# A change to a kernel

A Trainium2 kernel in Tile for eight cores. Each change is traced through the code before it is run; then its result is given, and at the end why.

## The inputs

From the reference program:

~~~python
kernel_name = 'mk_decoder_preln_d1_seqx_r4_ddf99a'
~~~

The reference program's inputs, by name, type and shape, before any split over the cores:

~~~text
x: bfloat16 [16, 256, 256]
ctx_1024: bfloat16 [16, 256, 256]
L0_attn_w_qkv: bfloat16 [256, 768]
L0_attn_w_out: bfloat16 [256, 256]
L0_xattn_igate_kernel: bfloat16 [768, 4]
L0_xattn_igate_bias: bfloat16 [4]
L0_xattn_fgate_kernel: bfloat16 [768, 4]
L0_xattn_fgate_bias: bfloat16 [4]
L0_xattn_outnorm_scale: bfloat16 [256]
L0_ffn_centroids: bfloat16 [16, 256]
L0_ffn_expert_biases: bfloat16 [16]
L0_ffn_Wr: bfloat16 [16, 256, 256]
L0_ffn_br: bfloat16 [16, 256]
L0_ffn_Ws: bfloat16 [2, 256, 256]
L0_ffn_bs: bfloat16 [2, 256]
~~~

## The kernel

This version passes the check below. Parts that the changes do not touch are left out, as marked.

~~~python
import ml_dtypes
import numpy as np
import concourse.bass as bass
import concourse.tile as tile
from concourse import mybir
F32 = mybir.dt.float32
BF16 = mybir.dt.bfloat16
ALU = mybir.AluOpType
ACT = mybir.ActivationFunctionType
AX = mybir.AxisListType
P = 128
BIG = 1.0e30
# ... lines 13 to 20 left out
def _tables():
# ... lines 22 to 24 left out
    st = np.repeat(np.sin(freqs), 2, axis=1)
    st[:, 0::2] *= -1.0
    cs = np.tile(np.concatenate([ct.T, st.T], axis=0), (4, 1))
    i = np.arange(128)
    ntri = np.where(i[:, None] <= i[None, :], -1.0, 0.0)
# ... lines 30 to 33 left out
    mtr = np.where(i[None, :] >= i[:, None], 0.0, -BIG)
    hcol = np.zeros((128, 4), np.float32)
    for h in range(4):
        for j in range(2):
            hcol[32 * j + h, h] = 1.0
    cenb = ident - (i[:, None] // 64 == i[None, :] // 64) / 64.0
    ca = np.concatenate([ident, perm], axis=1).astype(ml_dtypes.bfloat16)
    cb = np.concatenate([mnat, mnat, mtr, mtr, cenb, ntri, -np.ones((128, 128)), hcol], axis=1).astype(ml_dtypes.bfloat16)
    return cs.astype(np.float32), nid, ca, cb
def kernel(tc, ins, outs):
    nc = tc.nc
    x, ctx = ins["x"], ins["ctx_1024"]
    wqkv, wout = ins["L0_attn_w_qkv"], ins["L0_attn_w_out"]
    wig, big_, wfg, bfg = (ins["L0_xattn_igate_kernel"], ins["L0_xattn_igate_bias"], ins["L0_xattn_fgate_kernel"], ins["L0_xattn_fgate_bias"])
    osc = ins["L0_xattn_outnorm_scale"]
    cen, eb = ins["L0_ffn_centroids"], ins["L0_ffn_expert_biases"]
    Wr, br, Ws, bs = ins["L0_ffn_Wr"], ins["L0_ffn_br"], ins["L0_ffn_Ws"], ins["L0_ffn_bs"]
    out = outs[0]
    V, S, G, T = nc.vector, nc.scalar, nc.gpsimd, nc.tensor
    cs_np, nid_np, ca_np, cb_np = _tables()
    d_cs = nc.inline_tensor(cs_np, name="c_cs")
# ... lines 55 to 74 stand in the diff
        wq_sb = C.tile([P, 2, 768], BF16, name="wq_sb")
        nc.scalar.dma_start(out=wq_sb[:], in_=wqkv.rearrange("(c p) n -> p c n", p=P))
        ca = C.tile([P, 256], BF16, name="ca")
        nc.sync.dma_start(out=ca[:], in_=d_ca[:])
        S.preload_act_table_set("natural_log_exp_and_others")
        cst = C.tile([P, 256], F32, name="cst")
        nc.sync.dma_start(out=cst[:], in_=d_cs[:])
        nc.sync.dma_start(out=x_sb[:, 2:4, :], in_=xv[:, 2:4, :])
        wr_sb = C.tile([P, 2, 2, 256], BF16, name="wr_sb")
        nc.sync.dma_start(out=wr_sb[:], in_=Wr.rearrange("e (c p) d -> p e c d", p=P))
        ctx_sb = C.tile([P, 4, 256], BF16, name="ctx_sb")
        nc.sync.dma_start(out=ctx_sb[:], in_=ctx.rearrange("b (t p) d -> p (b t) d", p=P))
        cb = C.tile([P, 900], BF16, name="cb")
        nc.sync.dma_start(out=cb[:], in_=d_cb[:])
        wo_sb = C.tile([P, 2, 256], BF16, name="wo_sb")
        nc.sync.dma_start(out=wo_sb[:], in_=wout.rearrange("(c p) n -> p c n", p=P))
        nid4 = C.tile([4, 4], F32, name="nid4")
        nc.sync.dma_start(out=nid4[:], in_=d_nid[:])
        wg_sb = C.tile([P, 6, 2, 4], BF16, name="wg_sb")
        nc.sync.dma_start(out=wg_sb[:, :, 0, :], in_=wfg.rearrange("(c p) n -> p c n", p=P))
        nc.sync.dma_start(out=wg_sb[:, :, 1, :], in_=wig.rearrange("(c p) n -> p c n", p=P))
        gbrow = C.tile([1, 8], BF16, name="gbrow")
        nc.sync.dma_start(out=gbrow[:, 0:4], in_=bfg.rearrange("(o h) -> o h", o=1))
        nc.sync.dma_start(out=gbrow[:, 4:8], in_=big_.rearrange("(o h) -> o h", o=1))
# ... lines 99 to 114 left out
        ntri2, ntri, nones = cb[:, 640:896], cb[:, 640:768], cb[:, 768:896]
# ... lines 116 to 119 left out
        ones_row = C.tile([1, 256], BF16, name="ones_row")
        G.memset(ones_row[:], 1.0)
        half_row = C.tile([2, 128], BF16, name="half_row")
        G.memset(half_row[:], 0.5)
        onesf = C.tile([4, 256], F32, name="onesf")
        G.memset(onesf[:], 1.0)
# ... lines 126 to 128 left out
        ones_col = C.tile([P, 1], BF16, name="ones_col")
        V.memset(ones_col[:], 1.0)
        mrs = []
        for b in range(2):
            mr = C.tile([P, 256], BF16, name=f"mr{b}")
            G.memset(mr[:].bitcast(F32), 0.0)
            mrs.append(mr)
        gb2 = C.tile([1, 2, 8], BF16, name="gb2")
        junk = C.tile([P, 512], BF16, name="junk")
        V.memset(junk[:].bitcast(F32), 0.0)
        def warm(n, cols=512):
            pw = mm_tile([P, 512])
# ... lines 141 to 148 left out
        for t in range(4):
            m = C.tile([P, 8], F32, name=f"m2f{t}")
            G.memset(m[:], 3.0e38)
            m2f.append(m)
        def rstd_of(src_tiles, n, tag):
            mv = W.tile([P, n, 2], F32, name=f"mv{tag}", tag=f"mv{tag}")
            sts = []
            for s in src_tiles:
                st = W.tile([P, 6], F32, name="bnst", tag="bnst", bufs=4)
                V.bn_stats(out=st[:], in_=s)
                sts.append(st)
            for i, st in enumerate(sts):
                V.bn_aggr(out=mv[:, i, :], in_=st[:])
            ln = W.tile([P, n], F32, name=f"ln{tag}", tag=f"ln{tag}")
            S.activation(out=ln[:], in_=mv[:, :, 1], func=ACT.Ln, bias=eps[:])
            rs = W.tile([P, n], F32, name=f"rs{tag}", tag=f"rs{tag}")
            S.activation(out=rs[:], in_=ln[:], func=ACT.Exp, scale=-0.5)
# ... lines 166 to 168 left out
        def wprep(e):
            pt = tr_tile([P, 2, 256])
            for dc in range(2):
                for oc in range(2):
                    T.transpose(pt[:, dc, oc * 128 : oc * 128 + 128], wr_sb[:, e, oc, dc * 128 : dc * 128 + 128], ident)
            V.tensor_copy(out=wrt_my[:, e, :, :], in_=pt[:])
            if e == 0:
                return
            with tc.collective(replica_groups=[list(range(8))], shared_outs=[wrt[:]], sems=1) as cc:
                (recv,) = cc.sems
                inc = cc.remote_dma_broadcast_einops(
                    wrt[:], wrt_my[:].rearrange("p e c o -> p (e c o)"), remote_sem=recv, repeat="R p f -> S p R f"
                )
                cc.wait_inc(recv, inc, acquire=[wrt[:]])
        wpad = C.tile([P, 2, 32, 32], BF16, name="wpad")
        wqh = wq_sb[:, :, 0:512].rearrange("p c (h d) -> p c h d", d=16)
        def pad_weights(hs, copy):
            copy(out=wpad[:, :, hs, 0:16], in_=wqh[:, :, hs, :])
            for r in range(2):
                copy(out=wpad[:, :, hs, 16 + r : 32 : 2], in_=wqh[:, :, hs, 1 - r : 16 : 2])
# ... lines 189 to 194 left out
        ctxT = C.tile([P, 2, 512], BF16, name="ctxT")
        wsT = C.tile([P, 2, 256], BF16, name="wsT")
        cenT = C.tile([P, 2, 16], BF16, name="cenT")
        wg8 = C.tile([P, 4, 8], BF16, name="wg8")
        def front_stats(b):
            return rstd_of([x_sb[:, t, :] for t in (2 * b, 2 * b + 1)], 2, "a")
        def normed(src, b, mv_rs):
            mv, rs = mv_rs
            xns = []
            for i in range(2):
                xn = W.tile([P, 256], BF16, name="xn", tag="xn", bufs=4)
                V.tensor_scalar(out=xn[:], in0=src[:, 2 * b + i, :], scalar1=mv[:, i, 0:1], scalar2=rs[:, i : i + 1], op0=ALU.subtract, op1=ALU.mult)
                xns.append(xn)
            return xns
        def front_tr(b, xns, copy):
# ... lines 210 to 213 left out
            copy(out=xnT[:, :, b * 256 : b * 256 + 256], in_=pt[:])
        qcss = [C.tile([P, 4, 256], BF16, name=f"qcs{b}") for b in range(2)]
        def front_qk(b, g2, side):
            csb = cst[:].unsqueeze(1).to_broadcast([P, 2, 256])
            gs = slice(2 * g2, 2 * g2 + 2)
            hb, dst = ((0, qcss[b][:, gs, :]), (16, kT[:, b, gs, :]))[side]
            pp = mm_tile([P, 2, 256])
# ... lines 221 to 230 left out
            V.tensor_tensor(out=dst, in0=pp[:], in1=csb, op=ALU.mult)
        def front_perm(b, g2, copy):
            pr = mm_tile([P, 2, 256])
            for k in range(2):
                T.matmul(pr[:, k, :], lhsT=perm, rhs=qcss[b][:, 2 * g2 + k, :], start=True, stop=True)
            copy(out=qT1[:, b, 2 * g2 : 2 * g2 + 2, :], in_=pr[:])
        def front_v(b):
            pv = mm_tile([P, 2, 256])
# ... lines 239 to 242 left out
            for i in range(2):
                S.copy(out=vaug[:, b, :, i, :, 0:16], in_=pv[:, i, :].rearrange("p (g h d) -> p g h d", g=4, h=4))
        def scores(PA, b, s_):
            g, jp = divmod(s_, 2)
            ps = PA.tile([P, 2, 512], F32, name="sc", tag="sc", bufs=2)
            for jj in range(WARM_S):
                T.matmul(ps[:, jj, 384:512], lhsT=junk[:, 0:128], rhs=junk[:, 0:128], start=True, stop=True)
            for jj in range(2):
                j = 2 * jp + jj
                r = slice(32 * j, 32 * j + 32)
                T.matmul(ps[:, jj, 0:256], lhsT=kT[r, b, g, 0:128], rhs=qT1[r, b, g, :], start=True, stop=True)
                T.matmul(ps[:, jj, 256:384], lhsT=kT[r, b, g, 128:256], rhs=qT1[r, b, g, 128:256], start=True, stop=True)
            return ps
        def probs(ps):
            pT = W.tile([P, 2, 512], BF16, name="pT", tag="pT", bufs=4)
            S.activation(out=pT[:, :, 0:384], in_=ps[:, :, 0:384], func=ACT.Exp, scale=0.25)
# ... lines 259 to 262 left out
        on = C.tile([P, 2, 2, 2, 2, 64], BF16, name="on")
        oaccs = {}
        def pv_step(b, s_, pT):
            if s_ % 4 == 0:
                oaccs[b] = mm_tile([P, 2, 2, 4, 17])
            oacc = oaccs[b]
            g, jp = divmod(s_, 2)
            g2 = g % 2
            for jj in range(2):
                h = 2 * jp + jj
                T.matmul(oacc[:, 0, g2, h, :], lhsT=pT[:, jj, 0:128], rhs=vaug[:, b, g, 0, h, :], start=True, stop=True)
                T.matmul(oacc[:, 1, g2, h, :], lhsT=pT[:, jj, 128:256], rhs=vaug[:, b, g, 0, h, :], start=True, stop=False)
                T.matmul(oacc[:, 1, g2, h, :], lhsT=pT[:, jj, 256:384], rhs=vaug[:, b, g, 1, h, :], start=False, stop=True)
            if s_ % 4 == 3:
                ov = oacc[:].rearrange("p i g h d -> p (i g h) d")
                ri = ria[:, b, s_ // 4, :]
                V.reciprocal(out=ri, in_=ov[:, :, 16])
                V.tensor_tensor(
                    out=on[:, b, s_ // 4].rearrange("p i g (h d) -> p (i g h) d", d=16),
                    in0=ov[:, :, 0:16],
                    in1=ri.unsqueeze(2).to_broadcast([P, 16, 16]),
                    op=ALU.mult,
                )
        oTs = {}
        def out_tr(b, i, copy):
# ... lines 288 to 290 left out
            oTs[b, i] = W.tile([P, 2, 128], BF16, name="oT", tag="oT", bufs=4)
            copy(out=oTs[b, i][:], in_=pt[:])
        def out_proj(b, i):
            t = 2 * b + i
            pa = mm_tile([P, 256])
# ... lines 296 to 298 left out
        def redo(b):
# ... lines 300 to 302 left out
            onr = W.tile([P, 2, 2, 2, 64], BF16, name="onr", tag="onr", bufs=1)
            of = onr[:].rearrange("p c g i f -> p (c g i f)")
            with tc.For_i(0, 4, 1) as ig:
                qc = W.tile([P, 256], BF16, name="qc", tag="qc", bufs=1)
                V.tensor_copy(out=qc[:], in_=qf[:, bass.ds(ig * 256 + b * 1024, 256)])
                kc = W.tile([P, 256], BF16, name="kc", tag="kc", bufs=1)
                V.tensor_copy(out=kc[:], in_=kf[:, bass.ds(ig * 256 + b * 1024, 256)])
                va = W.tile([P, 2, 4, 17], BF16, name="va", tag="va", bufs=1)
                V.tensor_copy(out=va[:].rearrange("p i h d -> p (i h d)"), in_=vf[:, bass.ds(ig * 136 + b * 544, 136)])
                bk = mm_tile([P, 512])
                oacc = bk[:, 256:392].rearrange("p (i h d) -> p i h d", i=2, h=4)
                for h in range(4):
                    r = slice(32 * h, 32 * h + 32)
                    sn = W.tile([P, 512], F32, name="sn", tag="sn", bufs=1)
# ... lines 317 to 322 left out
                    nm = W.tile([P, 2], F32, name="nmr", tag="nmr", bufs=1)
                    V.tensor_reduce(out=nm[:, 0:1], in_=sn[:, 0:128], axis=AX.X, op=ALU.max, negate=True)
                    V.tensor_reduce(out=nm[:, 1:2], in_=sn[:, 128:384], axis=AX.X, op=ALU.max, negate=True)
                    V.tensor_scalar(out=nm[:], in0=nm[:], scalar1=0.25, scalar2=None, op0=ALU.mult)
                    pb = W.tile([P, 384], BF16, name="pb", tag="pb", bufs=1)
                    S.activation(out=pb[:, 0:128], in_=sn[:, 0:128], func=ACT.Exp, scale=0.25, bias=nm[:, 0:1])
                    S.activation(out=pb[:, 128:384], in_=sn[:, 128:384], func=ACT.Exp, scale=0.25, bias=nm[:, 1:2])
                    pt = tr_tile([P, 384])
                    for k in range(3):
                        T.transpose(pt[:, 128 * k : 128 * k + 128], pb[:, 128 * k : 128 * k + 128], ident)
                    pT = W.tile([P, 384], BF16, name="pTr", tag="pTr", bufs=1)
                    V.tensor_copy(out=pT[:], in_=pt[:])
                    v0, v1 = va[:, 0, h, :], va[:, 1, h, :]
                    T.matmul(oacc[:, 0, h, :], lhsT=pT[:, 0:128], rhs=v0, start=True, stop=True)
                    T.matmul(oacc[:, 1, h, :], lhsT=pT[:, 128:256], rhs=v0, start=True, stop=False)
                    T.matmul(oacc[:, 1, h, :], lhsT=pT[:, 256:384], rhs=v1, start=False, stop=True)
                ov = oacc.rearrange("p i h d -> p (i h) d")
                ri = W.tile([P, 8], F32, name="rir", tag="rir", bufs=1)
                V.reciprocal(out=ri[:], in_=ov[:, :, 16])
                V.tensor_tensor(
                    out=of[:, bass.ds(ig * 128, 128)].rearrange("p (h d) -> p h d", d=16),
                    in0=ov[:, :, 0:16],
                    in1=ri[:].unsqueeze(2).to_broadcast([P, 8, 16]),
                    op=ALU.mult,
                )
            for c in range(2):
                V.tensor_copy(out=on[:, b, c], in_=onr[:, c].rearrange("p g i f -> p i g f"))
            for i in range(2):
                out_tr(b, i, V.tensor_copy)
                out_proj(b, i)
            mlstm_tr(b, normed(x1, b, mlstm_stats(b)))
# ... lines 354 to 361 stand in the diff
            mx = W.tile([P, 2], BF16, name="mx", tag="mx")
            rr = ria[:, b].rearrange("p c h -> p (c h)")
            V.tensor_reduce(out=mx[:, 0:1], in_=rr, axis=AX.X, op=ALU.max)
            V.tensor_reduce(out=mx[:, 1:2], in_=rr, axis=AX.X, op=ALU.min)
            pm = tr_tile([1, 2, 128])
            for k in range(2):
                T.transpose(pm[:, k, :], mx[:, k : k + 1], ident)
            m2 = W.tile([1, 2], F32, name="m2", tag="m2")
            V.tensor_reduce(out=m2[:, 0:1], in_=pm[:, 0, :], axis=AX.X, op=ALU.max)
            V.tensor_reduce(out=m2[:, 1:2], in_=pm[:, 1, :], axis=AX.X, op=ALU.min)
            lo = W.tile([1, 1], F32, name="lo", tag="lo")
            V.tensor_scalar(out=lo[:], in0=m2[:, 1:2], scalar1=1e-25, scalar2=None, op0=ALU.is_lt)
            fl = W.tile([1, 1], mybir.dt.int32, name="fl", tag="fl")
            V.scalar_tensor_tensor(out=fl[:], in0=m2[:, 0:1], scalar=1e15, in1=lo[:], op0=ALU.is_gt, op1=ALU.max)
            return fl
        def prep_ctxT(b):
            pt = tr_tile([P, 2, 256])
            for i in range(2):
                for c in range(2):
                    T.transpose(pt[:, c, i * 128 : i * 128 + 128], ctx_sb[:, 2 * b + i, c * 128 : c * 128 + 128], ident)
            V.tensor_copy(out=ctxT[:, :, b * 256 : b * 256 + 256], in_=pt[:])
        def prep_vc(b, copy):
            pv = mm_tile([P, 2, 256])
            for i in range(2):
                for c in range(2):
                    tk = slice((2 * b + i) * 128, (2 * b + i) * 128 + 128)
                    T.matmul(pv[:, i, c * 128 : c * 128 + 128], lhsT=ctxT[:, c, tk], rhs=cenb, start=True, stop=True)
            copy(out=vc[:, 2 * b : 2 * b + 2, :, :], in_=pv[:].rearrange("p i (h d) -> p i h d", d=64))
        def prep_gw():
            wgv = wg_sb[:].rearrange("p c g h -> p c (g h)")
            G.tensor_scalar(out=wg8[:, 0:2], in0=wgv[:, 0:2], scalar1=8.0, scalar2=None, op0=ALU.mult)
            G.tensor_tensor(out=wg8[:, 2:4], in0=wgv[:, 2:4], in1=wgv[:, 4:6], op=ALU.add)
            G.tensor_copy(out=gb2[:], in_=gbrow[:].unsqueeze(1).to_broadcast([1, 2, 8]))
            G.tensor_tensor(out=wsm[:], in0=ws_sb[:, 0], in1=ws_sb[:, 1], op=ALU.add)
        wsm = C.tile([P, 2, 256], BF16, name="wsm")
        def prep_b():
            po = mm_tile([P, 256])
            T.matmul(po[:], lhsT=ones_row[:, 0:128], rhs=osc_row[:], start=True, stop=True)
            V.tensor_copy(out=oscb[:], in_=po[:])
            pt = tr_tile([P, 2, 256])
            for dc in range(2):
                for oc in range(2):
                    T.transpose(pt[:, dc, oc * 128 : oc * 128 + 128], wsm[:, oc, dc * 128 : dc * 128 + 128], ident)
            V.tensor_scalar(out=wsT[:], in0=pt[:], scalar1=0.5, scalar2=None, op0=ALU.mult)
            pt = tr_tile([P, 2, 16])
            for c in range(2):
                T.transpose(pt[:, c, :], cen_sb[:, c * 128 : c * 128 + 128], ident[0:16, 0:16])
            V.tensor_copy(out=cenT[:], in_=pt[:])
        qTs = [C.tile([P, 2, 256], BF16, name=f"mq{b}") for b in range(2)]
        def mlstm_stats(b):
            return rstd_of([x1[:, t, :] for t in (2 * b, 2 * b + 1)], 2, "b")
        def mlstm_tr(b, xns, dve=False):
            pt = tr_tile([P, 2, 256])
            for i in range(2):
                for c in range(2):
                    T.transpose(pt[:, c, i * 128 : i * 128 + 128], xns[i][:, c * 128 : c * 128 + 128], ident)
            if dve:
                V.tensor_scalar(out=qTs[b][:], in0=pt[:], scalar1=0.125, scalar2=None, op0=ALU.mult)
# ... lines 420 to 437 stand in the diff
            for i in range(2):
# ... lines 439 to 445 stand in the diff
            S.activation(out=ex[:], in_=fp, func=ACT.Abs)
            S.activation(out=ex[:], in_=ex[:], func=ACT.Exp, scale=-1.0)
            S.activation(out=ex[:], in_=ex[:], func=ACT.Ln, bias=one_c[:])
            V.scalar_tensor_tensor(out=lf[:], in0=fp, scalar=0.0, in1=ex[:], op0=ALU.min, op1=ALU.subtract)
            lfh = W.tile([P, 2, 4], BF16, name="lfh", tag="lfh")
            lfl = W.tile([P, 2, 4], BF16, name="lfl", tag="lfl")
            V.tensor_copy(out=lfh[:], in_=lf[:])
            V.tensor_tensor(out=lfl[:], in0=lf[:], in1=lfh[:], op=ALU.subtract)
            ai = W.tile([P, 2, 4], F32, name="ai", tag="ai")
            V.tensor_copy(out=ai[:], in_=pf[:, :, 4:8])
# ... lines 456 to 480 stand in the diff
            for i in range(2):
                gt["cs_mm", b](pcs[:, 1, i, :], i, False)
                T.matmul(pcs[:, 1, i, :], lhsT=M[:, i * 128 : i * 128 + 128], rhs=nid4[:], start=False, stop=True, skip_group_check=True)
            et = W.tile([P, 2, 4], F32, name="et", tag="et")
            S.activation(out=et[:], in_=pcs[:, 1], func=ACT.Exp)
# ... lines 486 to 504 stand in the diff
            S.activation(out=D[:, 0:256], in_=pd[:, 0:256], func=ACT.Exp, bias=at[:, 0, h : h + 1])
            S.activation(out=D[:, 256:384], in_=pd[:, 256:384], func=ACT.Exp, bias=at[:, 1, h : h + 1])
            dg = D[:].rearrange("p (a m) -> p a m", a=2)[:, :, 0:128]
            G.affine_select(out=dg, in_=dg, pattern=[[0, 2], [1, 128]], compare_op=ALU.is_ge, fill=0.0, base=0, channel_multiplier=-1)
            cm = W.tile([P, 384], BF16, name="cm", tag="cm", bufs=4)
            V.tensor_tensor(out=cm[:], in0=qks[:, hb, :], in1=D[:, 0:384], op=ALU.mult)
            return cm
# ... lines 512 to 526 stand in the diff
            et = gt["et", b]
            dn = gt["pcs", b][:, 2]
            sq = W.tile([P, 2, 4, 64], F32, name="sq", tag="sq")
            ss = W.tile([P, 2, 4], F32, name="ss", tag="ss")
            for i in range(2):
                S.activation(out=sq[:, i], in_=cv[:, i], func=ACT.Square)
            den = W.tile([P, 2, 4], F32, name="den", tag="den")
            V.scalar_tensor_tensor(out=den[:], in0=dn, scalar=-1.0, in1=et[:], op0=ALU.mult, op1=ALU.max)
            V.tensor_tensor(out=den[:], in0=den[:], in1=dn, op=ALU.max)
            V.tensor_scalar(out=den[:], in0=den[:], scalar1=1e-6, scalar2=None, op0=ALU.add)
            r = W.tile([P, 2, 4], F32, name="r", tag="r")
            V.reciprocal(out=r[:], in_=den[:])
            for i in range(2):
                V.tensor_reduce(out=ss[:, i], in_=sq[:, i], axis=AX.X, op=ALU.add)
            V.tensor_tensor(out=ss[:], in0=ss[:], in1=r[:], op=ALU.mult)
            V.tensor_tensor(out=ss[:], in0=ss[:], in1=r[:], op=ALU.mult)
            S.activation(out=ss[:], in_=ss[:], func=ACT.Ln, scale=1.0 / 64, bias=eps[:])
            S.activation(out=ss[:], in_=ss[:], func=ACT.Exp, scale=-0.5)
            V.tensor_tensor(out=r[:], in0=r[:], in1=ss[:], op=ALU.mult)
            nm = W.tile([P, 2, 4, 64], BF16, name="nm", tag="nm")
            for i, t in enumerate(Ts):
                V.tensor_tensor(out=nm[:, i], in0=cv[:, i], in1=r[:, i].unsqueeze(2).to_broadcast([P, 4, 64]), op=ALU.mult)
                nv = nm[:, i].rearrange("p h d -> p (h d)")
                V.tensor_tensor(out=nv, in0=nv, in1=oscb[:], op=ALU.mult)
# ... lines 551 to 553 left out
        ms = {}
        def moe_u(t):
            mv, rs = rstd_of([x2[:, t, :]], 1, "c")
            ub = W.tile([P, 256], BF16, name="ub", tag="ub")
            V.tensor_scalar(out=ub[:], in0=x2[:, t, :], scalar1=mv[:, 0, 0:1], scalar2=rs[:], op0=ALU.subtract, op1=ALU.mult)
            s1 = W.tile([P, 2], F32, name="s1", tag="s1")
            G.tensor_scalar(out=s1[:, 0:1], in0=rs[:], scalar1=1.0, scalar2=None, op0=ALU.add)
            G.tensor_tensor(out=s1[:, 1:2], in0=rs[:], in1=mv[:, 0, 0:1], op=ALU.mult)
            xu = W.tile([P, 256], F32, name="xu", tag="xu")
            G.tensor_scalar(out=xu[:], in0=x2[:, t, :], scalar1=s1[:, 0:1], scalar2=s1[:, 1:2], op0=ALU.mult, op1=ALU.subtract)
# ... lines 564 to 567 left out
            S.copy(out=uT[:], in_=pt[:])
            ms[t] = [uT, xu]
        def moe_route(t):
            uT, _ = ms[t]
            g4 = g4s[t]
            pr = mm_tile([P, 16])
            for c in range(2):
                T.matmul(pr[:], lhsT=uT[:, c, :], rhs=cenT[:, c, :], start=c == 0, stop=False)
            T.matmul(pr[:], lhsT=ones_row[:, 0:128], rhs=eb_sb[:], start=False, stop=True)
            sc = W.tile([P, 16], F32, name="scr", tag="scr")
            V.tensor_copy(out=sc[:], in_=pr[:])
            m8 = W.tile([P, 8], F32, name="m8", tag="m8")
            V.max(out=m8[:], in_=sc[:])
            nmx = W.tile([P, 1], F32, name="nmx", tag="nmx")
            V.tensor_scalar(out=nmx[:], in0=m8[:, 0:1], scalar1=-1.0, scalar2=None, op0=ALU.mult)
            e = W.tile([P, 16], F32, name="e", tag="e")
            es = W.tile([P, 1], F32, name="es", tag="es")
            S.activation(out=e[:], in_=sc[:], func=ACT.Exp, bias=nmx[:], accum_out=es[:])
            V.tensor_copy(out=m2f[t][:, 0:2], in_=m8[:, 0:2])
            rep = W.tile([P, 16], F32, name="rep", tag="rep")
            V.match_replace(out=rep[:], in_to_replace=m2f[t][:], in_values=sc[:], imm_value=-3.0e38)
            V.reciprocal(out=es[:], in_=es[:])
            V.scalar_tensor_tensor(out=e[:], in0=rep[:], scalar=-3.0e38, in1=e[:], op0=ALU.is_equal, op1=ALU.mult)
            V.tensor_scalar(out=g4[:, :, 0:16], in0=e[:].unsqueeze(1).to_broadcast([P, 4, 16]), scalar1=es[:], scalar2=None, op0=ALU.mult)
        def moe_gT(t):
            pg = tr_tile([P, 128])
            T.transpose(pg[:], g4s[t][:].rearrange("p a b -> p (a b)"), ident)
            gT = W.tile([P, 128], BF16, name="gT", tag="gT")
            V.tensor_copy(out=gT[:], in_=pg[:])
# ... lines 597 to 610 stand in the diff
                T.matmul(pb[:, e4, :], lhsT=ident[r, e_ : e_ + 1].to_broadcast([32, 128]), rhs=gT[r, :], start=True, stop=True)
            gbc = W.tile([P, 4, 128], BF16, name="gbc", tag="gbc", bufs=4)
            S.copy(out=gbc[:], in_=pb[:])
            gu = W.tile([P, 4, 2, 128], BF16, name="gu", tag="gu", bufs=8)
            V.tensor_tensor(
                out=gu[:],
                in0=uT[:].unsqueeze(1).to_broadcast([P, 4, 2, 128]),
                in1=gbc[:].unsqueeze(2).to_broadcast([P, 4, 2, 128]),
                op=ALU.mult,
            )
            ms[t][4][k] = gu
        def moe_mm(t, k):
            po, gu = ms[t][3], ms[t][4][k]
            for e4 in range(4):
                e_ = 4 * k + e4
                for c in range(2):
                    off = (e_ % 2) * 512 + c * 256
                    T.matmul(po[:], lhsT=gu[:, e4, c, :], rhs=wrt[:, e_ // 2, off : off + 256], start=False, stop=e_ == 15 and c == 1)
        def moe_out(t):
            xu, po = ms[t][1], ms[t][3]
            V.tensor_tensor(out=osb[:, t, :], in0=po[:], in1=xu[:], op=ALU.add)
        def gather(t):
            with tc.collective(replica_groups=[list(range(8))], shared_outs=[oall[:, t]], sems=1) as cc:
                (recv,) = cc.sems
                inc = cc.remote_dma_broadcast_einops(oall[:, t], osb[:, t, :], remote_sem=recv, repeat="R p f -> S p R f")
# ... lines 636 to 640 left out
        VC = V.tensor_copy
        with tc.manual_schedule(engines={PE, DVE}):
            warm(10)
            st0 = front_stats(0)
            pad_weights(slice(0, 16), VC)
            xn0 = normed(x_sb, 0, st0)
            front_tr(0, xn0, S.copy)
            pad_weights(slice(16, 32), VC)
            warm(3)
            st1 = front_stats(1)
            front_qk(0, 0, 0)
            front_qk(0, 0, 1)
            front_qk(0, 1, 0)
            xn1 = normed(x_sb, 1, st1)
            front_perm(0, 0, S.copy)
            front_qk(0, 1, 1)
            front_v(0)
            front_tr(1, xn1, VC)
            front_perm(0, 1, S.copy)
        prep_gw()
        steps = [(b, s_) for b in range(2) for s_ in range(8)]
        st = {}
        with tc.manual_schedule(engines={PE}):
            with tc.psum_pool(name="psa", bufs=2) as PA:
                extra = {
                    0: [lambda: front_qk(1, 0, 0)],
                    1: [lambda: front_qk(1, 0, 1)],
                    2: [lambda: front_v(1)],
                    3: [lambda: front_qk(1, 1, 0)],
                    4: [lambda: front_qk(1, 1, 1)],
# ... lines 671 to 683 stand in the diff
                for k, sb in enumerate(steps):
                    pTs.append(probs(pend[k]))
                    if k + 2 < 16:
# ... lines 687 to 761 stand in the diff
                    if t + 1 < 4:
                        moe_base(t + 1)
                        if t + 2 < 4:
                            moe_u(t + 2)
                        moe_mm(t + 1, 0)
                        if t + 2 < 4:
                            moe_route(t + 2)
                        moe_mm(t + 1, 1)
                        if t + 2 < 4:
                            moe_gT(t + 2)
~~~

## The check

Each version is built for the chip and then run in the instruction-level simulator with its race detector on. The run must end, and the outputs must be finite and agree with the reference within bounds. A version can fail by a data race, a semaphore race, a deadlock, NaN or inf, wrong values, a read of memory that it has not written, or a refusal by the build. The simulator fills memory that was never written with NaN and refuses most reads of bytes that still belong to an earlier tile. Tile gives a tile its slot at its first write; tiles of one tag take their slots in the order in which the code first writes them, while other ready work may be reordered; a deadlock over slots is found when the kernel is built.

## Change 1, to the kernel above

~~~diff
--- before.py
+++ after.py
@@ -55,20 +55,26 @@
     d_nid = nc.inline_tensor(nid_np, name="c_nid")
     d_ca = nc.inline_tensor(ca_np, name="c_ca")
     d_cb = nc.inline_tensor(cb_np, name="c_cb")
-    with tc.sbuf_pool(name="cst", bufs=1) as C, tc.sbuf_pool(name="wk", bufs=2) as W, tc.psum_pool(name="ps", bufs=4) as PS:
+    with tc.sbuf_pool(name="cst", bufs=1) as C, tc.sbuf_pool(name="wk", bufs=2) as W, tc.psum_pool(name="ps", bufs=3) as PS:
         fixed = {}
         def view(ap, shape):
             n = int(np.prod(shape[1:]))
             ap = ap[:, 0:n]
             return ap if len(shape) == 2 else ap.rearrange("p (a f) -> p a f", a=shape[1])
+        rg = {"n": 0, "pool": None}
+        def ring(shape, dt, name):
+            rg["n"] += 1
+            if rg["pool"] is not None and rg["n"] % 4 == 0:
+                return rg["pool"].tile(shape, dt, name=name, tag="h", bufs=1)
+            return PS.tile(shape, dt, name=name, tag="g", bufs=3)
         def tr_tile(shape, dt=BF16):
             if "tr" in fixed:
                 return view(fixed["tr"], shape)
-            return PS.tile(shape, dt, name="tr", tag="g", bufs=4)
+            return ring(shape, dt, "tr")
         def mm_tile(shape):
             if "mm" in fixed:
                 return view(fixed["mm"], shape)
-            return PS.tile(shape, F32, name="mm", tag="g", bufs=4)
+            return ring(shape, F32, "mm")
         x_sb = C.tile([P, 4, 256], BF16, name="x_sb")
         xv = x.rearrange("b (t p) d -> p (b t) d", p=P)
         nc.sync.dma_start(out=x_sb[:, 0:2, :], in_=xv[:, 0:2, :])
@@ -354,8 +360,8 @@
         def redo_if_unsafe(b, fl):
             flag = nc.values_load(fl[0:1, 0:1], skip_runtime_bounds_check_because="the flag is a comparison result, 0 or 1")
             with tc.If(flag != 0, preferred_fallthrough_block=False):
-                fixed["mm"] = PS.tile([P, 512], F32, name="mm", tag="g", bufs=4)
-                fixed["tr"] = PS.tile([P, 512], BF16, name="tr", tag="g", bufs=4)
+                fixed["mm"] = PS.tile([P, 512], F32, name="mm", tag="g", bufs=3)
+                fixed["tr"] = PS.tile([P, 512], BF16, name="tr", tag="g", bufs=3)
                 redo(b)
                 fixed.clear()
         def unsafe_flag(b):
@@ -420,18 +426,20 @@
             else:
                 S.mul(out=qTs[b][:], in_=pt[:], mul=0.125)
         gt = {}
-        def gates_ctx(PB, b):
+        def gates_ctx(pool, b):
             o = b * 256
-            pf = PB.tile([P, 2, 8], F32, name="pf", tag="h", bufs=4)
-            prow = PB.tile([4, 256], F32, name="prow", tag="h", bufs=4)
-            T.matmul(pf[:].rearrange("p i k -> p (i k)"), lhsT=ones_row[:, 0:128], rhs=gb2[:].rearrange("p i k -> p (i k)"), start=True, stop=False, skip_group_check=True)
+            gp = pool.tile([P, 512], F32, name="gp", tag=f"gp{b}", bufs=1)
+            prow = gp[0:4, 0:256]
+            pf = gp[:, 256:272].rearrange("p (i k) -> p i k", i=2)
+            pcs = gp[:, 272:296].rearrange("p (a i h) -> p a i h", a=3, i=2)
+            T.matmul(gp[:, 256:272], lhsT=ones_row[:, 0:128], rhs=gb2[:].rearrange("p i k -> p (i k)"), start=True, stop=False, skip_group_check=True)
             for i in range(2):
                 for c in range(2):
                     T.matmul(pf[:, i, :], lhsT=ctxT[:, c, o + i * 128 : o + i * 128 + 128], rhs=wg8[:, 2 + c, :], start=False, stop=False, skip_group_check=True)
-            T.matmul(prow[:], lhsT=gbrow[:, 4:8], rhs=ones_row[:], start=True, stop=False, skip_group_check=True)
-            for c in range(2):
-                T.matmul(prow[:], lhsT=wg8[:, 2 + c, 4:8], rhs=ctxT[:, c, o : o + 256], start=False, stop=False, skip_group_check=True)
-            gt["pf", b], gt["prow", b] = pf, prow
+            T.matmul(prow, lhsT=gbrow[:, 4:8], rhs=ones_row[:], start=False, stop=False, skip_group_check=True)
+            for c in range(2):
+                T.matmul(prow, lhsT=wg8[:, 2 + c, 4:8], rhs=ctxT[:, c, o : o + 256], start=False, stop=False, skip_group_check=True)
+            gt["pf", b], gt["prow", b], gt["pcs", b] = pf, prow, pcs
         def gates_q(b):
             pf, prow = gt["pf", b], gt["prow", b]
             qT = qTs[b]
@@ -439,7 +447,7 @@
                 for c in range(2):
                     T.matmul(pf[:, i, :], lhsT=qT[:, c, i * 128 : i * 128 + 128], rhs=wg8[:, c, :], start=False, stop=c == 1, skip_group_check=True)
             for c in range(2):
-                T.matmul(prow[:], lhsT=wg8[:, c, 4:8], rhs=qT[:, c, :], start=False, stop=False, skip_group_check=True)
+                T.matmul(prow, lhsT=wg8[:, c, 4:8], rhs=qT[:, c, :], start=False, stop=False, skip_group_check=True)
             lf = W.tile([P, 2, 4], F32, name="lf", tag="lf")
             ex = W.tile([P, 2, 4], F32, name="ex", tag="ex")
             fp = pf[:, :, 0:4]
@@ -456,25 +464,24 @@
             gt["lf", b], gt["ai", b] = (lfh, lfl), ai
         def gates_cs(b):
             prow, lfs = gt["prow", b], gt["lf", b]
-            mr = mrs[b]
-            for tl in lfs:
-                T.matmul(prow[:], lhsT=tl[:, 0, :], rhs=ntri2, start=False, stop=False, skip_group_check=True)
-                T.matmul(prow[:, 128:256], lhsT=tl[:, 1, :], rhs=ntri, start=False, stop=tl is lfs[1], skip_group_check=True)
-            M = W.tile([4, 256], F32, name="M", tag="M")
-            V.tensor_tensor_scan(out=M[:], data0=onesf[:], data1=prow[:], initial=-3.0e38, op0=ALU.mult, op1=ALU.max)
-            V.tensor_scalar(out=mr[0:4], in0=M[:], scalar1=-1.0, scalar2=None, op0=ALU.mult)
-            V.scalar_tensor_tensor(out=mr[32:36], in0=M[:], scalar=-1.0, in1=mr[0:4], op0=ALU.mult, op1=ALU.subtract)
-            pcs = mm_tile([P, 3, 2, 4])
+            mr, pcs = mrs[b], gt["pcs", b]
             def cs_mm(dst, i, last):
                 todo = [(ntri, 0)] if i == 0 else [(nones, 0), (ntri, 1)]
                 todo = [(w, tl[:, ii, :]) for tl in lfs for w, ii in todo]
                 for k, (w, rhs) in enumerate(todo):
-                    T.matmul(dst, lhsT=w, rhs=rhs, start=k == 0, stop=last and k == len(todo) - 1, skip_group_check=True)
+                    T.matmul(dst, lhsT=w, rhs=rhs, start=False, stop=last and k == len(todo) - 1, skip_group_check=True)
+            for tl in lfs:
+                T.matmul(prow, lhsT=tl[:, 0, :], rhs=ntri2, start=False, stop=False, skip_group_check=True)
+                T.matmul(prow[:, 128:256], lhsT=tl[:, 1, :], rhs=ntri, start=False, stop=tl is lfs[1], skip_group_check=True)
             for i in range(2):
                 cs_mm(pcs[:, 0, i, :], i, True)
+            M = W.tile([4, 256], F32, name="M", tag="M")
+            V.tensor_tensor_scan(out=M[:], data0=onesf[:], data1=prow, initial=-3.0e38, op0=ALU.mult, op1=ALU.max)
+            V.tensor_scalar(out=mr[0:4], in0=M[:], scalar1=-1.0, scalar2=None, op0=ALU.mult)
+            V.scalar_tensor_tensor(out=mr[32:36], in0=M[:], scalar=-1.0, in1=mr[0:4], op0=ALU.mult, op1=ALU.subtract)
             at = W.tile([P, 2, 4], F32, name="at", tag="at")
             V.tensor_tensor(out=at[:], in0=gt["ai", b][:], in1=pcs[:, 0], op=ALU.add)
-            gt["pcs", b], gt["at", b], gt["M", b] = pcs, at, M
+            gt["at", b], gt["M", b] = at, M
             gt["cs_mm", b] = cs_mm
         def gates_e(b):
             pcs, M = gt["pcs", b], gt["M", b]
@@ -486,19 +493,19 @@
             gt["et", b] = et
         cvs = {}
         qks = C.tile([P, 8, 384], BF16, name="qks")
-        def qk_raw(PB, b, h, copy):
+        def qk_raw(b, h, copy):
             o = b * 256
             qT = qTs[b]
             r = slice(64 * (h % 2), 64 * (h % 2) + 64)
             hp = h // 2
-            pk = PB.tile([P, 384], F32, name="pk", tag="h", bufs=4)
+            pk = mm_tile([P, 384])
             T.matmul(pk[:, 0:256], lhsT=ctxT[r, hp, o : o + 128], rhs=qT[r, hp, :], start=True, stop=True)
             T.matmul(pk[:, 256:384], lhsT=ctxT[r, hp, o + 128 : o + 256], rhs=qT[r, hp, 128:256], start=True, stop=True)
             copy(out=qks[:, 4 * b + h, :], in_=pk[:])
-        def decay(PB, b, h):
+        def decay(b, h):
             hb = 4 * b + h
             at, mr = gt["at", b], mrs[b]
-            pd = PB.tile([P, 384], F32, name="pd", tag="h", bufs=4)
+            pd = mm_tile([P, 384])
             T.matmul(pd[:, 0:256], lhsT=hcol[:, h : h + 1].to_broadcast([P, 128]), rhs=mr[:], start=True, stop=True)
             T.matmul(pd[:, 256:384], lhsT=hcol[:, h : h + 1].to_broadcast([P, 128]), rhs=mr[:, 128:256], start=True, stop=True)
             D = W.tile([P, 512], BF16, name="D", tag="D", bufs=4)
@@ -512,15 +519,15 @@
         def values(b, h, cm):
             t0, t1_ = 2 * b, 2 * b + 1
             if h == 0:
-                cvs[b] = mm_tile([P, 2, 4, 64])
+                cvs[b] = rg["pool"].tile([P, 2, 4, 64], F32, name="cv", tag="cv", bufs=2)
             cv = cvs[b]
             dn = gt["pcs", b][:, 2]
             T.matmul(cv[:, 0, h, :], lhsT=cm[:, 0:128], rhs=vc[:, t0, h, :], start=True, stop=True)
-            T.matmul(dn[:, 0, h : h + 1], lhsT=cm[:, 0:128], rhs=ones_col[:], start=True, stop=True)
+            T.matmul(dn[:, 0, h : h + 1], lhsT=cm[:, 0:128], rhs=ones_col[:], start=False, stop=True, skip_group_check=True)
             T.matmul(cv[:, 1, h, :], lhsT=cm[:, 128:256], rhs=vc[:, t0, h, :], start=True, stop=False)
             T.matmul(cv[:, 1, h, :], lhsT=cm[:, 256:384], rhs=vc[:, t1_, h, :], start=False, stop=True)
-            T.matmul(dn[:, 1, h : h + 1], lhsT=cm[:, 128:256], rhs=ones_col[:], start=True, stop=False)
-            T.matmul(dn[:, 1, h : h + 1], lhsT=cm[:, 256:384], rhs=ones_col[:], start=False, stop=True)
+            T.matmul(dn[:, 1, h : h + 1], lhsT=cm[:, 128:256], rhs=ones_col[:], start=False, stop=False, skip_group_check=True)
+            T.matmul(dn[:, 1, h : h + 1], lhsT=cm[:, 256:384], rhs=ones_col[:], start=False, stop=True, skip_group_check=True)
         def mlstm_out(b):
             Ts = (2 * b, 2 * b + 1)
             cv = cvs[b]
@@ -597,14 +604,15 @@
             ms[t] += [gT, None, {}]
         def moe_base(t):
             uT, gT = ms[t][0], ms[t][2]
-            po = ms[t][3] = mm_tile([P, 256])
+            po = ms[t][3] = rg["pool"].tile([P, 256], F32, name="po", tag="cv", bufs=2)
             T.matmul(po[:], lhsT=half_row[:], rhs=bss[:], start=True, stop=False)
             for c in range(2):
                 T.matmul(po[:], lhsT=uT[:, c, :], rhs=wsT[:, c, :], start=False, stop=False)
             T.matmul(po[:], lhsT=gT[0:16, :], rhs=brs[:], start=False, stop=False)
-        def moe_gu(PB, t, k):
+        def moe_gu(t, k):
             uT, gT = ms[t][0], ms[t][2]
-            pb = PB.tile([P, 4, 128], F32, name="pb", tag="h", bufs=4)
+            pool, tag = ((PS, "gp0"), (rg["pool"], "gp1"))[t > 0 and k % 2]
+            pb = pool.tile([P, 4, 128], F32, name="pb", tag=tag, bufs=1)
             r = slice(32 * k, 32 * k + 32)
             for e4 in range(4):
                 e_ = 32 * k + 4 * k + e4
@@ -671,13 +679,13 @@
                     5: [lambda: front_perm(1, 0, VC)],
                     6: [lambda: front_perm(1, 1, VC)],
                     7: [lambda: prep_ctxT(0)],
-                    8: [lambda: prep_ctxT(1)],
+                    8: [],
                     9: [lambda: out_tr(0, 0, VC), lambda: out_tr(0, 1, VC)],
                     10: [lambda: out_proj(0, 0), lambda: out_proj(0, 1), lambda: st.update(x0=normed(x1, 0, mlstm_stats(0)))],
-                    11: [lambda: wprep(0)],
-                    12: [lambda: st.update(f0=unsafe_flag(0))],
-                    13: [lambda: wprep(1)],
-                    14: [lambda: mlstm_tr(0, st["x0"], True), lambda: redo_if_unsafe(0, st["f0"])],
+                    11: [lambda: st.update(f0=unsafe_flag(0))],
+                    12: [lambda: prep_ctxT(1)],
+                    13: [lambda: gates_ctx(PS, 0)],
+                    15: [lambda: mlstm_tr(0, st["x0"], True), lambda: redo_if_unsafe(0, st["f0"]), lambda: gates_q(0)],
                 }
                 pend = [scores(PA, *steps[0]), scores(PA, *steps[1])]
                 pTs = []
@@ -687,75 +695,79 @@
                         pend.append(scores(PA, *steps[k + 2]))
                     if k > 0:
                         pv_step(*steps[k - 1], pTs[k - 1])
+                    if k == 15:
+                        pv_step(*steps[15], pTs[15])
                     for f in extra.get(k, ()):
                         f()
-                pv_step(*steps[15], pTs[15])
-            with tc.psum_pool(name="psb", bufs=4) as PB:
-                gates_ctx(PB, 0)
-                gates_q(0)
+            with tc.psum_pool(name="psb", bufs=1) as PB:
+                rg["pool"] = PB
+                cms = {}
+                qk_raw(0, 0, S.copy)
                 out_tr(1, 0, S.copy)
                 out_tr(1, 1, S.copy)
-                qk_raw(PB, 0, 0, S.copy)
+                qk_raw(0, 1, S.copy)
                 out_proj(1, 0)
                 out_proj(1, 1)
                 x1q = normed(x1, 1, mlstm_stats(1))
                 gates_cs(0)
-                qk_raw(PB, 0, 1, S.copy)
                 fl1 = unsafe_flag(1)
+                qk_raw(0, 2, S.copy)
+                qk_raw(0, 3, S.copy)
                 prep_vc(0, S.copy)
+                gates_ctx(PB, 1)
+                prep_b()
+                wprep(0)
                 gates_e(0)
-                cms = {}
-                cms[0, 0] = decay(PB, 0, 0)
-                cms[0, 1] = decay(PB, 0, 1)
-                qk_raw(PB, 0, 2, VC)
-                qk_raw(PB, 0, 3, VC)
+                cms[0, 0] = decay(0, 0)
+                cms[0, 1] = decay(0, 1)
                 mlstm_tr(1, x1q)
                 redo_if_unsafe(1, fl1)
-                gates_ctx(PB, 1)
-                cms[0, 2] = decay(PB, 0, 2)
+                gates_q(1)
+                cms[0, 2] = decay(0, 2)
+                cms[0, 3] = decay(0, 3)
+                qk_raw(1, 0, VC)
                 values(0, 0, cms[0, 0])
-                gates_q(1)
-                cms[0, 3] = decay(PB, 0, 3)
                 values(0, 1, cms[0, 1])
-                qk_raw(PB, 1, 0, VC)
+                gates_cs(1)
                 values(0, 2, cms[0, 2])
-                qk_raw(PB, 1, 1, VC)
-                prep_b()
                 values(0, 3, cms[0, 3])
                 mlstm_out(0)
-                gates_cs(1)
-                qk_raw(PB, 1, 2, VC)
-                qk_raw(PB, 1, 3, VC)
+                qk_raw(1, 1, S.copy)
+                qk_raw(1, 2, S.copy)
+                qk_raw(1, 3, S.copy)
                 prep_vc(1, S.copy)
+                wprep(1)
                 gates_e(1)
-                cms[1, 0] = decay(PB, 1, 0)
-                cms[1, 1] = decay(PB, 1, 1)
+                cms[1, 0] = decay(1, 0)
+                cms[1, 1] = decay(1, 1)
+                cms[1, 2] = decay(1, 2)
+                cms[1, 3] = decay(1, 3)
                 moe_u(0)
+                values(1, 0, cms[1, 0])
+                values(1, 1, cms[1, 1])
+                moe_route(0)
                 moe_u(1)
-                cms[1, 2] = decay(PB, 1, 2)
-                values(1, 0, cms[1, 0])
-                moe_route(0)
-                cms[1, 3] = decay(PB, 1, 3)
-                values(1, 1, cms[1, 1])
-                moe_route(1)
                 values(1, 2, cms[1, 2])
                 values(1, 3, cms[1, 3])
                 mlstm_out(1)
                 moe_gT(0)
-                for k in range(4):
-                    moe_gu(PB, 0, k)
+                moe_gu(0, 0)
+                moe_gu(0, 1)
+                moe_route(1)
                 moe_base(0)
                 moe_mm(0, 0)
+                moe_gu(0, 2)
+                moe_gu(0, 3)
                 moe_gT(1)
                 moe_mm(0, 1)
                 for t in range(4):
                     if t + 1 < 4:
-                        moe_gu(PB, t + 1, 0)
-                        moe_gu(PB, t + 1, 1)
+                        moe_gu(t + 1, 0)
+                        moe_gu(t + 1, 1)
                     moe_mm(t, 2)
                     if t + 1 < 4:
-                        moe_gu(PB, t + 1, 2)
-                        moe_gu(PB, t + 1, 3)
+                        moe_gu(t + 1, 2)
+                        moe_gu(t + 1, 3)
                     moe_mm(t, 3)
                     moe_out(t)
                     gather(t)
~~~

### Trace

**Step 1. Hunks in diff order.**
- Pools: `PS` goes from 4 to 3 `g` slots. `ring` sends every fourth request to tag `h` (bufs=1) of `rg["pool"]` once that is set.
- `redo_if_unsafe`: its two fixed tiles use `g` with bufs=3.
- `gates_ctx`: one bank `gp` holds `prow` (columns 0:256, partitions 0:4), `pf` (256:272) and `pcs` (272:296). Tags are `gp0` and `gp1`.
- `gates_q`, `gates_cs`: `prow` is now a view, `pcs` comes from `gt`, and `cs_mm` uses `start=False`. The scan moves behind the first `cs_mm` calls.
- `qk_raw`, `decay`: tiles come from `mm_tile`. `values`: `cv` moves to tag `cv` (bufs=2), and `dn` matmuls use `start=False`.
- `moe_base`: `po` moves to tag `cv`. `moe_gu`: `pb` moves to `gp0` or `gp1`.
- `extra` and the PB section are reordered; `wprep` moves into PB, and `pv_step(15)` moves before `extra[15]`.

**Step 2. PSUM space.** A bank is 2 KiB per partition and there are 8.
PA phase: `g` takes 3, `gp0` takes 1, and `sc` is `[P, 2, 512]` F32, which is 2 banks times bufs=2, so 4. Total 8.
PB phase: 3 + 1 in `PS`, then `h` 1, `cv` 2, `gp1` 1. Total 8.
`cv` is 2·4·64 = 512 fp32, `pb` is 4·128 = 512, `gp` is 512: one bank each. Tag `gp0` is first requested in the outer pool while PA is open; `C` likewise takes tiles after `W` was opened, and addresses are assigned at scheduling. The sum is exactly full and fits.

**Step 3. Does the shared `gp` bank lose a partial sum?** The Trainium skill's PSUM page says a start clears the written bits of the whole bank on the quadrants written, and that a matmul without it overwrites where the bit is clear and adds where it is set.
- The first matmul, `T.matmul(gp[:, 256:272], ... start=True`, writes 128 partitions, so all four quadrants are cleared and columns 256:272 are set.
- `prow` first: `start=False` on columns 0:256, bits clear, overwrite. The two ctx matmuls, the `gates_q` pair and the `ntri` ones add.
- `pcs[:, 0, 0, :]`: columns 272:276, first `ntri` with `lfh` overwrites, `lfl` adds. `pcs[:, 0, 1, :]`: `nones` overwrites, three more add.
- `pcs[:, 1]`: the same, then `M` times `nid4` adds.
- `dn[:, 0, h]`: one write each, overwrite. `dn[:, 1, h]`: overwrite, then add.

No later matmul into `gp` has `start=True`, and PE order is fixed by `manual_schedule(engines={PE})`. The bits are per quadrant and column; `prow` sets columns 0:256 only, which nothing else uses. The sums are intact.

**Step 4. Are unwritten cells read?** `tensor_tensor_scan` reads `prow`, 4 × 256, all written. ACT and DVE read `pf` after `gates_q`. `at` reads `pcs[:, 0]`, both `i` written. `et` reads `pcs[:, 1]` after both `i`. `mlstm_out` reads `pcs[:, 2]`, filled by h = 0..3. None is short.

**Step 5. Bank collisions inside `gp`.** PE writes `pcs` near ACT and DVE reads of `pf` and `prow`, in one bank. These are one tile, and Tile's bank tracker serializes two engines on a bank of one tensor. PE writes have K of 1, 128 or 4, all starting at row 0, so no two different row positions meet. `pf` is read while `prow` is still open; all matmuls into `gp` carry `skip_group_check=True`, the `dn` ones newly so. The skill allows a synchronised read in the middle of a group.

**Step 6. Three `g` slots in the front.** There PE and DVE are both in code order. Each printed function but `warm` takes a tile, writes it and gives its reader before the next request. One slot would already progress.

**Step 7. Three `g` slots in the PA loop.** `oacc` spans four steps. At k=1 `pv_step` for step 0 takes one, and k=1, 2, 3 each take a short tile; k=4 ends the group. At k=9 `oacc` is taken, followed by two `out_tr`, two `out_proj` at k=10, `unsafe_flag(0)` at 11: five short tiles on two free slots. Would a strict rotation stall? The old program also asked for more tiles than its other three slots while `oacc` was held (k=9 to 11: 2+2+1), and slots come from a free pool. Each short tile has its reader in its own function and needs no later PE work. At k=15, `pv_step(*steps[15], ...)` closes `oacc` before `redo_if_unsafe(0, ...)`, which needs two slots. Three are available.

**Step 8. PB tags.**
- `h`, one slot: ring tiles only, each drained by its own function.
- `cv`: `cvs[0]`, `cvs[1]`, then `po` 0 waits for `mlstm_out(0)`, `po` 1 for `mlstm_out(1)`; `po` 2 follows `moe_out(0)`. All precede in code.
- `gp0`: gates of b=0 end at `mlstm_out(0)`; `moe_gu(0, k)` follows. The index `t > 0 and k % 2` is False for t=0, so all four go to `gp0`, each emptied by `S.copy`. For t=1, k=0 uses `gp0`, k=1 `gp1`, free after `mlstm_out(1)`.
- `redo_if_unsafe(1)`: two `g` slots, with only `gp0`, `gp1` live across it.

No cycle appears.

**Step 9. SBUF rings.** `cm` has bufs=4; four decays of b=0 now precede `values(0, 0)`, giving exactly four live. The b=1 decays follow `values(0, 3)`. `gu` has 8; at loop t=0 the live set is at most (0,2), (0,3), (1,0)–(1,3), six. `xn` has 4: `x0` takes two, the redo two more.

**Step 10. Moved reads.** `gates_ctx(PS, 0)` at k=13 needs `ctxT` half 0 (k=7), `wg8` and `gb2` (`prep_gw` before). `gates_ctx(PB, 1)` needs half 1 (k=12). `gates_q(0)` stands after `mlstm_tr` and the redo, so it takes the repaired `qTs[0]`; `qk_raw(0, 0)` is later still. For b=1, `mlstm_tr`, redo, `gates_q(1)`, `qk_raw(1, 0)` keep that order. `prep_b` writes `oscb` before `mlstm_out(0)`. `unsafe_flag(0)` at k=11 needs `ria[:, 0]`, finished by the k=8 `pv_step`.

**Step 11. `wprep` in PB.** `wprep(0)` fills part of `wrt_my`, `wprep(1)` the rest and broadcasts; `cc.wait_inc(recv, inc, acquire=[wrt[:]])` precedes the first `moe_mm(0, 0)`. The definition of `wrt` is not printed. The collective stands outside any `If`.

**Step 12. Operand legality.** The scan has one PSUM input, `prow`, beside `onesf` in SBUF. `den` and `at` ops each have one PSUM input. No GpSimd operand is in PSUM. `prow` starts at partition 0.

**Step 13. Weighing.** No fault was found. The riskiest new access is the `start=False` accumulation of `prow`, `pcs` and `dn` in the bank shared with `pf`; it is closed by the single `start=True` on `gp[:, 256:272]`, which covers all four quadrants. The remaining doubt is the full PSUM and the checks on groups sharing a bank. The forecast is that the version passes.

Verdict before the run: it passes the check (chance of passing: 85 in 100).

### Result

The version passed the check.

## Why change 1 passed

A near version read memory that it had not written, or went out of bounds:

~~~text
concourse.bass_interp.WorkerFailure: Worker process crashed during simulation: 1 (exit code 1), 2 (exit code 1), 3 (exit code 1), 4 (exit code 1), 5 (exit code 1), 6 (exit code 1), 7 (exit code 1), 8 (exit code 1)
Worker 1 raised RuntimeError: Attempt to read data for sbuf tensor oscb_187 (id: 51) accessed memory that's uninitialized
(The other workers' errors are in this exception's `raised`, and on stderr.)
~~~

From that version to this one:

~~~diff
--- before.py
+++ after.py
@@ -716,4 +716,5 @@
                 prep_vc(0, S.copy)
                 gates_ctx(PB, 1)
+                prep_b()
                 wprep(0)
                 gates_e(0)
@@ -733,5 +734,4 @@
                 mlstm_out(0)
                 qk_raw(1, 1, S.copy)
-                prep_b()
                 qk_raw(1, 2, S.copy)
                 qk_raw(1, 3, S.copy)
~~~

The easiest place to break is the order of `prep_b()` against `mlstm_out(0)`, because change 1 moves `prep_b()` while `mlstm_out(0)` keeps its place behind `values(0, 3, cms[0, 3])`. `mlstm_out` multiplies by `oscb` in `V.tensor_tensor(out=nv, in0=nv, in1=oscb[:], op=ALU.mult)`. The only printed write of that tile is `V.tensor_copy(out=oscb[:], in_=po[:])` inside `prep_b`. Tile derives dependencies from the accesses in code order, so a read written earlier than its write waits for nothing.

In this version `prep_b()` follows `gates_ctx(PB, 1)` and stands well before `mlstm_out(0)`; the kernel before the change also called it earlier, just ahead of `values(0, 3, cms[0, 3])`. The near version called it after `mlstm_out(0)` and `qk_raw(1, 1, S.copy)`. Its run stopped with `sbuf tensor oscb_187 (id: 51) accessed memory that's uninitialized`, which names the tile but not the reading instruction; the two versions differ only in where `prep_b()` is called, and among the calls between the two places the only printed read of `oscb` is the one in `mlstm_out`, so that is the reader. The deciding rule, that memory must be written before it is read, comes from the check and the message.

The other large risk is the shared `gp` bank. One `start=True` on `gp[:, 256:272]` clears all four quadrants, and every later matmul of the gates and of `dn` into the bank uses `start=False` on columns that no other group uses, which the Trainium skill's PSUM page makes sound within one bank.

On a chip. No chip run of this version is shown, and a pass in the simulator leaves that open.

The trace in hindsight. Step 10 decided the near version's point with "`prep_b` writes `oscb` before `mlstm_out(0)`", though step 13 ranked the shared `gp` bank as riskier; step 3's account of that bank recounts correctly. Step 9's "at most (0,2), (0,3), (1,0)–(1,3), six" is a bound and not a count. In code order `moe_mm(0, 2)` consumes (0,2) before `moe_gu(1, 2)`, so five are live; six is reached only if the later `gu` writes run ahead of that matmul, and eight slots cover both. Steps 6 to 8 rest partly on left-out lines, such as the reader in `out_proj`. The result settles step 13's two doubts: full PSUM and the checks on groups in one bank.

To carry over. When a rescheduling moves a helper that fills a constant tile, find every consumer of that tile and check that the helper's call still precedes the first one in code order. When several accumulations that are open at once are merged into one PSUM bank, check that in each quadrant used only the first matmul clears it.
